# A change to a kernel

A Trainium2 kernel in raw Bass. Each change is traced through the code before it is run; then its result is given, and at the end why.

## The inputs

From the reference program:

~~~python
kernel_name = 'mk_cond_resid_d4_seqx_r8_8c8696'
~~~

The reference program's inputs, by name, type and shape:

~~~text
x: float32 [8, 256, 128]
cond_8: float32 [8, 8]
L0_cond_weight: float32 [8, 128, 128]
L0_cond_mask: float32 [128, 128]
L0_cond_bias: float32 [128]
L1_cond_W_base: float32 [128, 128]
L1_cond_b_base: float32 [128]
L1_cond_As: float32 [8, 16, 128]
L1_cond_Bs: float32 [8, 128, 16]
L2_cond_skill_gate: float32 [8, 128, 512]
L2_cond_skill_up: float32 [8, 128, 512]
L2_cond_skill_down: float32 [8, 512, 128]
L2_cond_shared_gate: float32 [128, 512]
L2_cond_shared_up: float32 [128, 512]
L2_cond_shared_down: float32 [512, 128]
L3_cond_W_up: float32 [8, 256, 128]
L3_cond_b_up: float32 [8, 256]
L3_cond_W_gate: float32 [8, 256, 128]
L3_cond_b_gate: float32 [8, 256]
L3_cond_W_down: float32 [8, 128, 256]
L3_cond_b_down: float32 [8, 128]
~~~

## The kernel

This version passes the check below. Parts that the changes do not touch are left out, as marked.

~~~python
from contextlib import ExitStack
import numpy as np
import concourse.bass as bass
from concourse import mybir
F32 = mybir.dt.float32
F32R = mybir.dt.float32r
I32 = mybir.dt.int32
ALU = mybir.AluOpType
ACT = mybir.ActivationFunctionType
AX_X = mybir.AxisListType.X
P = 128
B, S, D = 8, 256, 128
E = 8
RANK = 16
LORA_SCALE = 32.0 / RANK
I_MOE = 512
H_L3 = 256
TOKENS = B * S
PAIR = 2 * S
PAIRS = B // 2
SLAB = 3 * 256
SLAB_GU = 512
WIDE = 2 * SLAB_GU + 256
RAW_AT = SLAB_GU
DOWN_AT = 2 * SLAB_GU
HALVES = I_MOE // 256
SLABS_EXPERTS = E * HALVES
SLABS_L3 = E
MOE_LAYER_SCALE = 1.0 / 12
TBLK = D // RANK
UNITS_SHARED = PAIRS * 4
UNITS_ROUTED = B * 4
PREPS = UNITS_ROUTED + B
R0 = UNITS_SHARED
T0 = UNITS_SHARED + UNITS_ROUTED
W_SLOTS = 4
H_SLOTS = 4
DOWN_LAG = 3
ACC_AT = 2
ACC_BIAS = 2
WARM_UP = 4
HI_UNIT = {2: 0, 3: 1, 5: 2, 6: 3, 8: 4, 9: 5, 10: 6, 11: 7}
X2_AFTER_UNIT = {0: 1, 3: 2, 5: 3}
HI_L3_Q = {2 * e + 2: e for e in range(E)}
LO_L3_Q = {4 * k + 5: k for k in range(E // 2)}
BIAS_POOL_Q = 1
BIAS_DVE_Q = 8
POOL_SUMS = (0, 1, 2, 4)
FINISHED = (3, 5, 6, 7)
DMA = 16
C_COND = 0
C_ROW = C_COND + B * E
C_DIAG = C_ROW + B
C_RANK = C_DIAG + B * RANK
C_VECS = C_RANK + E
C_W = C_VECS + 2 + 5 * E
C_COLS = C_W + 4 * P
def build(nc, x_first, first_in, second_in, third_in, x_rest, slabs_moe, slabs_l3, slabs_shared, outT):
    with ExitStack() as ctx:
        def sb(name, shape, dt=F32):
            return ctx.enter_context(nc.sbuf_tensor(name, shape, dt))
        def bank(name):
            return ctx.enter_context(nc.psum_tensor(name, [P, 512], F32))
        def sem(name):
            return ctx.enter_context(nc.semaphore(name))
# ... lines 66 to 68 left out
        taken = [0]
        def early(*shape):
            n = int(np.prod(shape))
            at = taken[0]
            taken[0] += n
            part = scratch[:, at:at + n]
            return part if len(shape) == 1 else part.rearrange("p (a b) -> p a b", b=shape[1])
        x_res = sb("x_res", [P, TOKENS])
        cond_all = sb("cond_all", [P, C_COLS])
        second_sb = early(6, P)
        third_sb = early(4, P)
        zeros = early(S)
        cond_sb = cond_all[:, C_COND:C_ROW].rearrange("p (b e) -> p b e", e=E)
        cond_row = cond_all[:, C_ROW:C_DIAG]
        y_diag = cond_all[:, C_DIAG:C_RANK]
        rank_e = cond_all[:, C_RANK:C_VECS]
        lora_bT, mask = second_sb[:, 4, :], second_sb[:, 5, :]
        lora_a, w_baseT, ident, lora_aT = (third_sb[:, k, :] for k in range(4))
        w_l0_parts = [cond_all[:, C_W:C_COLS].rearrange("p (k o) -> p k o", o=P), second_sb[:, 0:4, :]]
        bias_l0, bias_l1 = cond_all[:, C_VECS:C_VECS + 1], cond_all[:, C_VECS + 1:C_VECS + 2]
        bias_l3 = cond_all[:, C_VECS + 2:C_W].rearrange("p (k e) -> p k e", e=E)
        cond_scaled = sb("cond_scaled", [P, B])
        lora_bw = early(B, P)
        base_i = early(P)
        a_bias_y = sb("a_bias_y", [P, B])
        w0_b = early(B, P)
        r1_b = early(B, P)
        m_b = early(B, P)
        c_b = sb("c_b", [P, B])
# ... lines 98 to 122 left out
        dn_hi = sb("dn_hi", [P, W_SLOTS, 256], F32R)
        dn_lo = sb("dn_lo", [P, W_SLOTS, 256], F32R)
        h_act = sb("h_act", [P, 2, 512])
        h_hi = sb("h_hi", [P, H_SLOTS, 512], F32R)
        h_lo = sb("h_lo", [P, H_SLOTS, 512], F32R)
        out_part = sb("out_part", [P, 2, S])
        table_first = sb("table_first", [P, 2])
        gate_ps = [bank("gate0"), bank("gate1")]
        up_ps = [bank("up0"), bank("up1"), bank("up2"), bank("up3")]
        acc_ps = ctx.enter_context(nc.psum_tensor("acc", [P, 2 * 512], F32))
        l3_up = [up_ps[0], up_ps[1], up_ps[3]]
        last_gate = [gate_ps[1][:, 0:S], gate_ps[0][:, 0:S]]
        last_up = [up_ps[1][:, 0:S], acc_ps[:, 512 + S:1024]]
        m_banks = [gate_ps[0][:, 0:S], gate_ps[1][:, 0:S], up_ps[1][:, 0:S], acc_ps[:, S:2 * S]]
        d_first, d_second, d_third, d_x, d_x_rest = (
            sem(n) for n in ("d_first", "d_second", "d_third", "d_x", "d_x_rest"))
        d_expert = [sem(f"d_expert{e}") for e in range(E)]
        d_l3 = [sem(f"d_l3_{k}") for k in range(E // 2)]
        d_gu = [sem(f"d_gu{k}") for k in range(W_SLOTS)]
        moe_hi, moe_lo = sem("moe_hi"), sem("moe_lo")
        l3_hi, l3_lo = sem("l3_hi"), sem("l3_lo")
        d_shared = [sem("d_shared0"), sem("d_shared1")]
        d_out = sem("d_out")
        dve_step, zeros_ready = sem("dve_step"), sem("zeros_ready")
        scaled_ready, bias_prod_ready = sem("scaled_ready"), sem("bias_prod_ready")
        bw_ready, base_ready = sem("bw_ready"), sem("base_ready")
# ... lines 149 to 153 left out
        w0_sum, lora_sum = sem("w0_sum"), sem("lora_sum")
        w0_ready, r1_ready = sem("w0_ready"), sem("r1_ready")
        m_sum, m_ready = sem("m_sum"), sem("m_ready")
        a_bias_sum, a_bias_ready, c_sum = sem("a_bias_sum"), sem("a_bias_ready"), sem("c_sum")
        x2_first_sum, x2_sum, x2_ready, x2_hi_half, x2_hi, x2_lo = (
            sem(n) for n in ("x2_first_sum", "x2_sum", "x2_ready", "x2_hi_half", "x2_hi", "x2_lo"))
        shift_ready, exp_ready, table_ready = sem("shift_ready"), sem("exp_ready"), sem("table_ready")
# ... lines 161 to 164 left out
        down_done = sem("down_done")
        acc_read = sem("acc_read")
        wd_hi_done, wd_lo_done = sem("wd_hi_done"), sem("wd_lo_done")
        biased, summed, finished = sem("biased"), sem("summed"), sem("finished")
        x3_hi, x3_lo = sem("x3_hi"), sem("x3_lo")
        block = ctx.enter_context(nc.Block())
        def acc(group, n):
            return acc_ps[:, bass.ds((group % 2) * 512, n)]
        def l3_acc(t):
            return (acc(0, S), acc(1, S), up_ps[2][:, 0:S], acc(0, S), up_ps[3][:, 0:S], gate_ps[1][:, 0:S],
                    gate_ps[0][:, 0:S], up_ps[0][:, 0:S])[t]
        def slab_of(engine, q):
            return engine.value_load(slab_at[0:1, bass.ds(q, 1)], min_val=0,
                                     max_val=(SLABS_EXPERTS + SLABS_L3 - 1) * WIDE)
        def slab_cols(at, offset, n):
            return slabs_flat[:, bass.ds(at + offset, n)]
        def hi_part(first, n):
            return slabs[:, first:first + n, 0:SLAB_GU]
        def raw_part(first, n):
            return slabs[:, first:first + n, RAW_AT:RAW_AT + SLAB_GU]
        def x2_ps(b):
            if b < 2:
                return up_ps[2 + b][:, 0:S]
            return acc_ps[:, 512 + (b % 2) * S:512 + (b % 2 + 1) * S]
        def h_of(u):
            return up_ps[u % 4][:] if u < T0 else l3_up[(u - T0) % 3][:]
        def rows(ap, b):
            return ap.unsqueeze(1).to_broadcast([P, b, ap.shape[-1]])
        slabs_flat = slabs[:].rearrange("p s w -> p (s w)")
        @block.sync
        def _(sp):
            sp.dma_start(cond_all[:, :], first_in).then_inc(d_first, DMA)
            sp.dma_start(second_sb[:, :, :], second_in).then_inc(d_second, DMA)
            sp.dma_start(third_sb[:, :, :], third_in).then_inc(d_third, DMA)
            sp.dma_start(x_res[:, 0:PAIR], x_first).then_inc(d_x, DMA)
            sp.dma_start(sh_raw[:, 0:SLAB], slabs_shared[0]).then_inc(d_shared[0], DMA)
            sp.dma_start(sh_raw[:, SLAB:], slabs_shared[1]).then_inc(d_shared[1], DMA)
            sp.dma_start(x_res[:, PAIR:], x_rest).then_inc(d_x_rest, DMA)
            for e in range(E):
                sp.dma_start(slabs[:, 2 * e:2 * e + 2, RAW_AT:], slabs_moe[:, 2 * e:2 * e + 2, :]).then_inc(d_expert[e], DMA)
            for k in range(E // 2):
                if k == 1:
                    sp.wait_ge(x2_sum, PAIRS - 1)
                first = SLABS_EXPERTS + 2 * k
                sp.dma_start(slabs[:, first:first + 2, RAW_AT:], slabs_l3[:, 2 * k:2 * k + 2, :]).then_inc(d_l3[k], DMA)
            sp.wait_ge(table_ready, 1)
            sp.wait_ge(moe_lo, E)
            for q in range(PREPS):
                if q == UNITS_ROUTED:
# ... lines 214 to 219 left out
            for t in (0, 1, 2, 3, 5, 6, 7):
                if t in POOL_SUMS:
                    sp.wait_ge(summed, POOL_SUMS.index(t) + 1)
                else:
                    sp.wait_ge(finished, FINISHED.index(t) + 1)
                at = slice(t * S, (t + 1) * S)
                sp.dma_start(outT[:, at], x_res[:, at]).then_inc(d_out, DMA)
            sp.wait_ge(d_out, B * DMA)
        @block.tensor
        def _(pe):
            def mm(out, lhsT, rhs, start, stop):
                return nc.tensor.matmul(out, lhsT, rhs, start=start, stop=stop)
            def split_product(out, a_hi, a_lo, b_hi, b_lo, start=True, stop=True):
                mm(out, a_hi, b_hi, start, False)
                mm(out, a_hi, b_lo, False, False)
                return mm(out, a_lo, b_hi, False, stop)
            pe.wait_ge(zeros_ready, 1)
            for _ in range(WARM_UP):
                mm(acc_ps[:, 0:S], zeros[:, 0:P], zeros[:], True, True)
            for k in range(2):
                pe.wait_ge((d_first, d_second)[k], DMA)
                for i in range(4):
                    last = mm(up_ps[2 + k][:, i * P:(i + 1) * P], w_l0_parts[k][:, i, :], y_diag, True, True)
                last.then_inc(w0_sum, 1)
            pe.wait_ge(d_third, DMA)
            def lora(out, first_b, n):
                mm(out, lora_a, lora_bw[:, first_b:first_b + n, :].rearrange("p b o -> p (b o)"),
                   True, True).then_inc(lora_sum, 1)
            pe.wait_ge(bw_ready, 1)
            lora(gate_ps[0][:, 0:S], 0, 2)
            mm(acc_ps[:, 512:512 + B], lora_aT, bias_l0.to_broadcast([P, B]), True, True).then_inc(a_bias_sum, 1)
            pe.wait_ge(bw_ready, 2)
            lora(gate_ps[1][:], 2, 4)
            def matrix(p):
                pe.wait_ge(r1_ready, (1, 3, 3, 3)[p])
                pe.wait_ge(w0_ready, 2)
                if p == 3:
                    pe.wait_ge(acc_read, ACC_BIAS)
                for b in (2 * p, 2 * p + 1):
                    at = (b % 2) * P
                    last = mm(m_banks[p][:, at:at + P], w0_b[:, b, :], r1_b[:, b, :], True, True)
                last.then_inc(m_sum, 1)
            matrix(0)
            pe.wait_ge(bw_ready, 3)
            lora(up_ps[1][:, 0:S], 6, 2)
            pe.wait_ge(base_ready, 1)
            pe.wait_ge(a_bias_ready, 1)
            mm(acc_ps[:, 0:B], base_i[:], bias_l0.to_broadcast([P, B]), True, False)
            mm(acc_ps[:, 0:B], lora_bT, a_bias_y[:], False, True).then_inc(c_sum, 1)
            pe.wait_ge(d_x, DMA)
            def first_x2():
                pe.wait_ge(m_ready, 1)
                for b in range(2):
                    mm(x2_ps(b), m_b[:, b, :], x_res[:, b * S:(b + 1) * S], True, True).then_inc(x2_first_sum, 1)
            def x2(p):
                pe.wait_ge(m_ready, p + 1)
                pe.wait_ge(d_x_rest, DMA)
                if p == 1:
                    pe.wait_ge(a_bias_ready, 1)
                else:
                    pe.wait_ge(x2_ready, p)
                    pe.wait_ge(x2_lo, p)
                for k in range(2):
                    b = 2 * p + k
                    last = mm(x2_ps(b), m_b[:, b, :],
                              x_res[:, b * S:(b + 1) * S], True, True)
                last.then_inc(x2_sum, 1)
            def gate_free(u):
                if u >= 2:
                    pe.wait_ge(act_done, u - 1 if u <= T0 + 1 else T0 + 2 * (u - 1 - T0))
            def up_free(u):
                if u in (2, 3):
                    pe.wait_ge(x2_ready, 1)
                    pe.wait_ge(x2_lo, 1)
                elif u >= T0:
                    pe.wait_ge(h_lo_done, (T0 - 3, T0 - 2, T0)[u - T0] if u < T0 + 3 else u - 2)
                elif u >= 4:
                    pe.wait_ge(h_lo_done, u - 3)
            def up_bank(u):
                return up_ps[u % 4] if u < T0 else l3_up[(u - T0) % 3]
            def shared_up(p, c):
                u = 4 * p + c
                gate_free(u)
                up_free(u)
                at = (c // 2) * SLAB + (c % 2) * P
                tok = bass.ds(p * PAIR, PAIR)
                for out, off, done in ((gate_ps[c % 2], 0, gate_ready), (up_ps[c], 256, up_ready)):
                    w = slice(at + off, at + off + P)
                    split_product(out[:], sh_hi[:, w], sh_lo[:, w], x_hi[:, tok], x_lo[:, tok]).then_inc(done, 1)
            def first_shared_up():
# ... lines 310 to 318 left out
                for out, w, done in parts:
                    mm(out[:], sh_hi[:, w], x_lo[:, 0:PAIR], False, True).then_inc(done, 1)
            def hidden_split(u):
                pe.wait_ge(h_hi_done, u + 1)
                pe.wait_ge(h_lo_done, u + 1)
            def acc_bank_free(group):
                pe.wait_ge(acc_read, group + 1)
            def shared_down(p, c):
                u = 4 * p + c
                hidden_split(u)
                if c == 0:
                    acc_bank_free(p)
                if u == 0:
                    pe.wait_ge(m_ready, PAIRS)
                if u == 4:
                    pe.wait_ge(x2_ready, PAIRS)
                    pe.wait_ge(x2_lo, PAIRS)
                at = (c // 2) * SLAB + SLAB_GU + (c % 2) * P
                w = slice(at, at + P)
                split_product(acc(p, 512), sh_hi[:, w], sh_lo[:, w], h_hi[:, c, :], h_lo[:, c, :],
                              c == 0, c == 3).then_inc(down_done, 1)
            def weights_here(q):
                pe.wait_ge(d_gu[q % W_SLOTS], (q // W_SLOTS + 1) * DMA)
            def gate_up_split(q, off):
                slot = q % W_SLOTS
                return (w_gu[:, slot, off:off + P], w_gu[:, slot, SLAB_GU + off:SLAB_GU + off + P])
# ... lines 345 to 354 left out
            def slab_down(u, q, out, start, stop):
                hidden_split(u)
                pe.wait_ge(wd_hi_done, q + 1)
                pe.wait_ge(wd_lo_done, q + 1)
                for c in range(2):
                    w = slice(c * P, (c + 1) * P)
                    h = slice(c * S, (c + 1) * S)
                    last = split_product(out, dn_hi[:, q % W_SLOTS, w], dn_lo[:, q % W_SLOTS, w],
                                         h_hi[:, u % H_SLOTS, h], h_lo[:, u % H_SLOTS, h],
                                         start and c == 0, stop and c == 1)
                last.then_inc(down_done, 1)
            def routed_down(q):
                b, j = q // 4, q % 4
                if j == 0:
                    acc_bank_free(PAIRS + b)
                slab_down(R0 + q, q, acc(b, S), j == 0, j == 3)
            first_x2()
            matrix(1)
            matrix(2)
# ... lines 374 to 377 left out
            for u in range(1, UNITS_SHARED):
                p, c = u // 4, u % 4
                if p == 0:
                    pe.wait_ge(sh_hi_ready, c // 2 + 1)
                    pe.wait_ge(sh_lo_ready, c // 2 + 1)
                    pe.wait_ge(m_ready, 3)
                if c == 0:
                    pe.wait_ge(x2_hi, p + 1)
                    pe.wait_ge(x2_lo, p + 1)
# ... lines 387 to 450 left out
        def _(act):
# ... lines 452 to 455 left out
            for group in ((0, 1), (2, 3, 4, 5), (6, 7)):
                for b in group:
                    last = nc.scalar.activation(lora_bw[:, b], lora_bT, ACT.Identity, scale=cond_scaled[:, b:b + 1])
                last.then_inc(bw_ready, 1)
            def round_shared(k):
                act.wait_ge(d_shared[k], DMA)
                at = slice(k * SLAB, (k + 1) * SLAB)
                nc.scalar.activation(sh_hi[:, at], sh_raw[:, at], ACT.Copy).then_inc(sh_hi_ready, 1)
            def round_x2(p):
                act.wait_ge(x2_sum, p)
                for b in (2 * p, 2 * p + 1):
                    last = nc.scalar.activation(x_hi[:, b * S:(b + 1) * S], x2_ps(b), ACT.Identity, bias=c_b[:, b:b + 1])
                last.then_inc(x2_hi, 1)
            round_shared(0)
            act.wait_ge(top2_ready, 1)
            act.wait_ge(zeros_ready, 2)
            nc.scalar.activation(exp_pick[:], shift_pick[:], ACT.Exp).then_inc(second_ready, 1)
            nc.scalar.activation(table_first[:, 0:1], cond_sb[:, 0, 0:1], ACT.Gelu_apprx_tanh)
            act.wait_ge(x2_first_sum, 1)
            act.wait_ge(acc_read, ACC_BIAS)
            nc.scalar.activation(x_hi[:, 0:S], x2_ps(0), ACT.Identity, bias=c_b[:, 0:1]).then_inc(x2_hi_half, 1)
            round_shared(1)
            def gelu(u):
                act.wait_ge(gate_ready, u + 1)
                if u >= 2:
                    act.wait_ge(prod_done, u - 1)
                nc.scalar.activation(h_act[:, u % 2, :], gate_ps[u % 2][:], ACT.Gelu_apprx_tanh).then_inc(act_done, 1)
            def round_h(u):
                act.wait_ge(prod_done, u + 1)
                if u >= H_SLOTS:
                    act.wait_ge(down_done, u + 1 - H_SLOTS)
                nc.scalar.activation(h_hi[:, u % H_SLOTS, :], h_of(u), ACT.Copy).then_inc(h_hi_done, 1)
            def round_expert(e):
                act.wait_ge(d_expert[e], DMA)
                nc.scalar.activation(hi_part(2 * e, 2).bitcast(F32R), raw_part(2 * e, 2), ACT.Copy).then_inc(moe_hi, 1)
            def round_l3(e):
                act.wait_ge(d_l3[e // 2], DMA)
                first = SLABS_EXPERTS + e
                nc.scalar.activation(hi_part(first, 1).bitcast(F32R), raw_part(first, 1), ACT.Copy).then_inc(l3_hi, 1)
            def round_down(q):
                at = slab_of(act, q)
                if q >= W_SLOTS:
                    act.wait_ge(down_done, R0 + q - W_SLOTS + 1)
                nc.scalar.activation(dn_hi[:, q % W_SLOTS, :], slab_cols(at, DOWN_AT, 256),
                                     ACT.Copy).then_inc(wd_hi_done, 1)
# ... lines 501 to 515 left out
            def add_bias(t):
                act.wait_ge(down_done, T0 + t + 1)
                if POOL_SUMS.index(t) >= 2:
                    act.wait_ge(summed, POOL_SUMS.index(t) - 1)
                nc.scalar.activation(out_part[:, POOL_SUMS.index(t) % 2, :], l3_acc(t), ACT.Identity,
                                     bias=bias_b[:, 4, t:t + 1]).then_inc(biased, 1)
# ... lines 522 to 553 left out
        def _(pool):
            steps = [0]
            def then(ins):
                steps[0] += 1
                ins.then_inc(pool_step, 1)
                pool.wait_ge(pool_step, steps[0])
            def over_e(ap):
                return ap.unsqueeze(2).to_broadcast([P, B, E])
            def lo_shared(k):
                at = slice(k * SLAB, (k + 1) * SLAB)
                pool.wait_ge(d_shared[k], DMA)
                pool.wait_ge(sh_hi_ready, k + 1)
                nc.gpsimd.tensor_tensor(sh_lo[:, at], sh_raw[:, at],
                                        sh_hi[:, at].bitcast(F32), ALU.subtract).then_inc(sh_lo_ready, 1)
            pool.wait_ge(top1_ready, 1)
            nc.gpsimd.tensor_tensor(shifted[:], cond_sb, over_e(top1[:]), ALU.subtract).then_inc(shift_ready, 1)
            pool.wait_ge(d_third, DMA)
            nc.gpsimd.tensor_tensor(base_i[:], ident, w_baseT, ALU.add).then_inc(base_ready, 1)
            pool.wait_ge(hit_ready, 1)
            nc.gpsimd.tensor_tensor(key[:], hit[:, 1], rows(rank_e, B), ALU.mult).then_inc(key_ready, 1)
            lo_shared(0)
            pool.wait_ge(first_ready, 1)
            table = slab_at[0:1, 0:UNITS_ROUTED].rearrange("p (b k h) -> p k b h", k=2, h=HALVES)
            for k in range(2):
# ... lines 578 to 580 left out
            nc.gpsimd.tensor_scalar(slab_at[0:1, UNITS_ROUTED:], first[0:1, 0], -float(WIDE),
                                    float((SLABS_EXPERTS + E) * WIDE), ALU.mult, ALU.add).then_inc(table_ready, 1)
            lo_shared(1)
            pool.wait_ge(second_ready, 1)
# ... lines 585 to 597 left out
            def lo_down(q):
                at = slab_of(pool, q)
                pool.wait_ge(wd_hi_done, q + 1)
                nc.gpsimd.tensor_tensor(dn_lo[:, q % W_SLOTS, :], slab_cols(at, DOWN_AT, 256),
                                        dn_hi[:, q % W_SLOTS, :].bitcast(F32), ALU.subtract).then_inc(wd_lo_done, 1)
            def lo_x3(b):
                pool.wait_ge(x3_hi, b + 1)
                at = slice(b * S, (b + 1) * S)
                nc.gpsimd.tensor_tensor(x_lo[:, at], x_res[:, at], x_hi[:, at].bitcast(F32),
                                        ALU.subtract).then_inc(x3_lo, 1)
            def lo_l3(k):
                pool.wait_ge(l3_hi, 2 * k + 2)
                first = SLABS_EXPERTS + 2 * k
                nc.gpsimd.tensor_tensor(raw_part(first, 2).bitcast(F32R), raw_part(first, 2), hi_part(first, 2),
                                        ALU.subtract).then_inc(l3_lo, 1)
# ... lines 613 to 623 left out
            def add_residual(t):
                pool.wait_ge(biased, POOL_SUMS.index(t) + 1)
                at = slice(t * S, (t + 1) * S)
                nc.gpsimd.tensor_tensor(x_res[:, at], out_part[:, POOL_SUMS.index(t) % 2, :], x_res[:, at],
                                        ALU.add).then_inc(summed, 1)
# ... lines 629 to 636 left out
        def _(dve):
            V = nc.vector
            steps = [0]
            def then(ins):
                steps[0] += 1
                ins.then_inc(dve_step, 1)
                dve.wait_ge(dve_step, steps[0])
            def over_e(ap):
                return ap.unsqueeze(2).to_broadcast([P, B, E])
            def choose_biases():
                then(V.tensor_reduce(bias_b[:], bias_prod[:], AX_X, ALU.add))
            V.memset(zeros[:], 0.0).then_inc(zeros_ready, 1)
            V.memset(shift_pick[:, 0], 0.0).then_inc(zeros_ready, 1)
            dve.wait_ge(d_first, DMA)
            V.tensor_scalar(cond_scaled[:], cond_row, LORA_SCALE, None, ALU.mult).then_inc(scaled_ready, 1)
            V.tensor_reduce(top1[:], cond_sb, AX_X, ALU.max).then_inc(top1_ready, 1)
            dve.wait_ge(top1_ready, 1)
            then(V.tensor_tensor(hit[:, 0], cond_sb, over_e(top1[:]), ALU.is_equal))
            then(V.tensor_tensor(key[:], hit[:, 0], rows(rank_e, B), ALU.mult))
            then(V.tensor_reduce(first[:, 0], key[:], AX_X, ALU.max))
            then(V.tensor_tensor(one_hot[:], rows(rank_e, B), over_e(first[:, 0]), ALU.is_equal))
            dve.wait_ge(d_second, DMA)
            def mask_w0(k):
                dve.wait_ge(w0_sum, k + 1)
                kk = slice(4 * k, 4 * k + 4)
                V.tensor_tensor(
                    w0_b[:].rearrange("o b (k t) -> o k b t", t=RANK)[:, kk],
                    up_ps[2 + k][:].rearrange("o (k b t) -> o k b t", k=4, t=RANK),
                    mask.rearrange("o (k t) -> o k t", t=RANK)[:, kk].unsqueeze(2).to_broadcast([P, 4, B, RANK]),
                    ALU.mult).then_inc(w0_ready, 1)
            mask_w0(0)
            dve.wait_ge(shift_ready, 1)
            then(V.scalar_tensor_tensor(rest[:], one_hot[:], -3.0e38, shifted[:], ALU.mult, ALU.add))
            V.tensor_reduce(shift_pick[:, 1], rest[:], AX_X, ALU.max).then_inc(top2_ready, 1)
            dve.wait_ge(top2_ready, 1)
            V.tensor_tensor(hit[:, 1], rest[:], over_e(shift_pick[:, 1]), ALU.is_equal).then_inc(hit_ready, 1)
            mask_w0(1)
            dve.wait_ge(base_ready, 1)
            def add_base(k, first_b, n, bank):
                dve.wait_ge(lora_sum, k + 1)
                V.tensor_tensor(r1_b[:, first_b:first_b + n, :], bank.rearrange("c (b o) -> c b o", b=n),
                                rows(base_i[:], n), ALU.add).then_inc(r1_ready, 1)
            def combine(k):
                dve.wait_ge(m_sum, k + 1)
                bb = slice(2 * k, 2 * k + 2)
                V.tensor_tensor(m_b[:, bb, :], m_banks[k].rearrange("c (b o) -> c b o", b=2),
                                r1_b[:, bb, :], ALU.add).then_inc(m_ready, 1)
            add_base(0, 0, 2, gate_ps[0][:, 0:S])
            dve.wait_ge(a_bias_sum, 1)
            V.tensor_tensor(a_bias_y[:], acc_ps[:, 512:512 + B], cond_scaled[:], ALU.mult).then_inc(a_bias_ready, 1)
            add_base(1, 2, 4, gate_ps[1][:])
            dve.wait_ge(r1_ready, 1)
            combine(0)
            add_base(2, 6, 2, up_ps[1][:, 0:S])
            dve.wait_ge(key_ready, 1)
            V.tensor_reduce(first[:, 1], key[:], AX_X, ALU.max).then_inc(first_ready, 1)
            dve.wait_ge(c_sum, 1)
            V.tensor_scalar(c_b[:], acc_ps[:, 0:B], bias_l1, None, ALU.add).then_inc(acc_read, ACC_BIAS)
            dve.wait_ge(acc_read, ACC_BIAS)
            dve.wait_ge(x2_first_sum, 2)
            V.tensor_scalar(x_hi[:, S:2 * S], x2_ps(1), c_b[:, 1:2], None, ALU.add).then_inc(x2_hi, 1)
            def split_x2(p):
                dve.wait_ge(x2_hi, p + 1)
                for b in (2 * p, 2 * p + 1):
                    at = slice(b * S, (b + 1) * S)
                    last = V.scalar_tensor_tensor(x_lo[:, at], x2_ps(b), c_b[:, b:b + 1], x_hi[:, at].bitcast(F32),
                                                  ALU.add, ALU.subtract)
                last.then_inc(x2_lo, 1)
            def keep_x2(p):
                for b in (2 * p, 2 * p + 1):
                    at = slice(b * S, (b + 1) * S)
                    last = V.tensor_scalar(x_res[:, at], x2_ps(b), c_b[:, b:b + 1], None, ALU.add)
                last.then_inc(x2_ready, 1)
            dve.wait_ge(x2_hi_half, 1)
            split_x2(0)
            dve.wait_ge(r1_ready, 3)
            combine(1)
            combine(2)
            keep_x2(0)
            def lo_h(u):
                dve.wait_ge(h_hi_done, u + 1)
                V.tensor_tensor(h_lo[:, u % H_SLOTS, :], h_of(u),
                                h_hi[:, u % H_SLOTS, :].bitcast(F32), ALU.subtract).then_inc(h_lo_done, 1)
            def product(u, weight=None):
                k = u % 2
                dve.wait_ge(act_done, u + 1)
                dve.wait_ge(up_ready, u + 1)
                if weight is None:
                    ins = V.tensor_tensor(h_of(u), h_act[:, k, :], h_of(u), ALU.mult)
                else:
                    ins = V.scalar_tensor_tensor(h_of(u), h_act[:, k, :], weight, h_of(u), ALU.mult, ALU.mult)
                ins.then_inc(prod_done, 1)
            def add_acc(group, n, down):
                at = slice(group * n, (group + 1) * n)
                dve.wait_ge(down_done, down)
                V.tensor_tensor(x_res[:, at], acc(group, n), x_res[:, at], ALU.add).then_inc(acc_read, 1)
            def round_x3(b):
                dve.wait_ge(acc_read, ACC_BIAS + PAIRS + b + 1)
                at = slice(b * S, (b + 1) * S)
                V.tensor_copy(x_hi[:, at], x_res[:, at]).then_inc(x3_hi, 1)
            def weigh():
                dve.wait_ge(exp_ready, 1)
                then(V.tensor_reduce(exp_sum[:], expd[:], AX_X, ALU.add))
                V.reciprocal(exp_sum[:], exp_sum[:]).then_inc(sum_ready, 1)
            def normalise():
                dve.wait_ge(total_ready, 1)
                V.reciprocal(w_sum[:], w_sum[:]).then_inc(scale_ready, 1)
# ... lines 744 to 760 left out
            for q in range(UNITS_ROUTED):
# ... lines 762 to 767 left out
                if j == ACC_AT:
                    if b == 0:
                        add_acc(PAIRS - 1, PAIR, R0)
                    else:
                        add_acc(b - 1, S, R0 + 4 * b)
                if j == 3 and b > 0:
                    round_x3(b - 1)
            def finish(t):
                dve.wait_ge(down_done, T0 + t + 1)
                at = slice(t * S, (t + 1) * S)
                V.scalar_tensor_tensor(x_res[:, at], l3_acc(t), bias_b[:, 4, t:t + 1], x_res[:, at],
                                       ALU.add, ALU.add).then_inc(finished, 1)
            for t in range(B - 1):
                u = T0 + t
                dve.wait_ge(up_ready, u + 1)
                for c in range(2):
                    dve.wait_ge(act_done, T0 + 2 * t + c + 1)
                    at = slice(c * S, (c + 1) * S)
                    last = V.scalar_tensor_tensor(h_of(u)[:, at], h_of(u)[:, at], bias_b[:, 2 + c, t:t + 1],
                                                  h_act[:, t % 2, at], ALU.add, ALU.mult)
                last.then_inc(prod_done, 1)
                lo_h(u - 1)
                if t == ACC_AT:
                    add_acc(B - 1, S, T0)
                if t == ACC_AT + 1:
                    round_x3(B - 1)
            finish(3)
            t = B - 1
            u = T0 + t
            for c in range(2):
                dve.wait_ge(act_done, T0 + 2 * t + c + 1)
                dve.wait_ge(up_ready, u + 1 + c)
                at = slice(c * S, (c + 1) * S)
                V.scalar_tensor_tensor(last_up[c], last_up[c], bias_b[:, 2 + c, t:t + 1],
                                       h_act[:, t % 2, at], ALU.add, ALU.mult).then_inc(prod_done, 1)
                if c == 0:
                    lo_h(u - 1)
# ... lines 805 to 811 left out
def cond_layout(cond, vecs, w_l0):
    p = np.arange(P)
    c = np.zeros((P, C_COLS), np.float32)
    c[:, C_COND:C_ROW] = cond.reshape(1, B * E)
    c[:, C_ROW:C_DIAG] = cond.T[p // RANK]
    diag = c[:, C_DIAG:C_RANK].reshape(P, B, RANK)
    diag[p, :, p % RANK] = cond.T[p // RANK]
    c[:, C_DIAG:C_RANK] = diag.reshape(P, B * RANK)
    c[:, C_RANK:C_VECS] = E - np.arange(E)
    c[:, C_VECS:C_W] = vecs
    c[:, C_W:] = w_l0.reshape(P, 4 * P)
    return c
def kernel(x, cond_8, L0_cond_weight, L0_cond_mask, L0_cond_bias, L1_cond_W_base, L1_cond_b_base,
           L1_cond_As, L1_cond_Bs, L2_cond_skill_gate, L2_cond_skill_up, L2_cond_skill_down,
           L2_cond_shared_gate, L2_cond_shared_up, L2_cond_shared_down, L3_cond_W_up, L3_cond_b_up,
           L3_cond_W_gate, L3_cond_b_gate, L3_cond_W_down, L3_cond_b_down):
    import concourse.bacc as bacc
    from concourse.bass_utils import run_bass_kernel_spmd
    a = np.asarray
    cat = np.concatenate
    def moe_slabs(gate, up, down):
        n = gate.shape[0]
        cols = [w.reshape(n, D, HALVES, 256).transpose(1, 0, 2, 3) for w in (gate, up)]
        rows = down.reshape(n, HALVES, 2, P, D).transpose(3, 0, 1, 2, 4).reshape(P, n, HALVES, 2 * D)
        return cat([*cols, rows], axis=3).reshape(P, n * HALVES, SLAB)
    up3, gate3 = (a(w).transpose(2, 0, 1) for w in (L3_cond_W_up, L3_cond_W_gate))
    down3 = a(L3_cond_W_down).transpose(2, 0, 1).reshape(2, P, E, D).transpose(1, 2, 0, 3).reshape(P, E, 2 * D)
    slabs_moe = moe_slabs(a(L2_cond_skill_gate), a(L2_cond_skill_up), a(L2_cond_skill_down))
    slabs_l3 = cat([up3, gate3, down3], axis=2)
    slabs_shared = moe_slabs(a(L2_cond_shared_gate)[None], a(L2_cond_shared_up)[None],
                             a(L2_cond_shared_down)[None]).reshape(P, HALVES * SLAB)
    w_l0 = a(L0_cond_weight).reshape(E, D, TBLK, RANK).transpose(0, 3, 2, 1).reshape(P, TBLK, D)
    second = cat([w_l0[:, 4:], a(L1_cond_Bs).transpose(0, 2, 1).reshape(P, 1, D), a(L0_cond_mask)[:, None]], axis=1)
    third = np.stack([a(L1_cond_As).reshape(P, D), a(L1_cond_W_base).T, np.eye(P, dtype=np.float32),
                      a(L1_cond_As).reshape(P, D).T], axis=1)
    chunks = [a(v).reshape(E, 2, P).transpose(2, 1, 0).reshape(P, 2 * E) for v in (L3_cond_b_up, L3_cond_b_gate)]
    vecs = cat([a(L0_cond_bias)[:, None], a(L1_cond_b_base)[:, None], *chunks, a(L3_cond_b_down).T], axis=1)
    xT = a(x).transpose(2, 0, 1).reshape(P, TOKENS)
    data = {
        "x_first": xT[:, 0:PAIR], "x_rest": xT[:, PAIR:], "first_in": cond_layout(a(cond_8), vecs, w_l0[:, 0:4]),
        "second_in": second, "third_in": third,
        "slabs_moe": slabs_moe, "slabs_l3": slabs_l3, "slabs_shared": slabs_shared.reshape(P, HALVES, SLAB).transpose(1, 0, 2),
    }
    data = {k: np.ascontiguousarray(v) for k, v in data.items()}
    nc = bacc.Bacc("TRN2", target_bir_lowering=False, num_devices=1, dynamic_dma_scratch_size=1024)
    args = {k: nc.dram_tensor(k, v.shape, F32, kind="ExternalInput").ap() for k, v in data.items()}
    outT = nc.dram_tensor("outT", (P, TOKENS), F32, kind="ExternalOutput").ap()
    build(nc, outT=outT, **args)
    r = run_bass_kernel_spmd(nc, [data], core_ids=[0])
    got = r.results[0]["outT"]
    return np.ascontiguousarray(got.reshape(P, B, S).transpose(1, 2, 0))
~~~

## The check

Each version is built for the chip and then run in the instruction-level simulator with its race detector on. The run must end, and the outputs must be finite and agree with the reference within bounds. A version can fail by a data race, a semaphore race, a deadlock, NaN or inf, wrong values, a read of memory that it has not written, or a refusal by the build. The simulator fills memory that was never written with NaN and refuses most reads of bytes that still belong to an earlier tile.

## Change 1, to the kernel above

~~~diff
--- before.py
+++ after.py
@@ -38,7 +38,7 @@
 DOWN_LAG = 3
 ACC_AT = 2
 ACC_BIAS = 2
-WARM_UP = 4
+WARM_UP = (256, 256, 128)
 HI_UNIT = {2: 0, 3: 1, 5: 2, 6: 3, 8: 4, 9: 5, 10: 6, 11: 7}
 X2_AFTER_UNIT = {0: 1, 3: 2, 5: 3}
 HI_L3_Q = {2 * e + 2: e for e in range(E)}
@@ -54,8 +54,8 @@
 C_RANK = C_DIAG + B * RANK
 C_VECS = C_RANK + E
 C_W = C_VECS + 2 + 5 * E
-C_COLS = C_W + 4 * P
-def build(nc, x_first, first_in, second_in, third_in, x_rest, slabs_moe, slabs_l3, slabs_shared, outT):
+C_COLS = C_W + 2 * P
+def build(nc, x_first, first_in, second_in, third_in, fourth_in, x_rest, slabs_moe, slabs_l3, slabs_shared, outT):
     with ExitStack() as ctx:
         def sb(name, shape, dt=F32):
             return ctx.enter_context(nc.sbuf_tensor(name, shape, dt))
@@ -75,16 +75,19 @@
             return part if len(shape) == 1 else part.rearrange("p (a b) -> p a b", b=shape[1])
         x_res = sb("x_res", [P, TOKENS])
         cond_all = sb("cond_all", [P, C_COLS])
-        second_sb = early(6, P)
+        second_sb = early(5, P)
         third_sb = early(4, P)
-        zeros = early(S)
+        fourth_sb = early(3, P)
+        zeros = early(P)
         cond_sb = cond_all[:, C_COND:C_ROW].rearrange("p (b e) -> p b e", e=E)
         cond_row = cond_all[:, C_ROW:C_DIAG]
         y_diag = cond_all[:, C_DIAG:C_RANK]
         rank_e = cond_all[:, C_RANK:C_VECS]
-        lora_bT, mask = second_sb[:, 4, :], second_sb[:, 5, :]
-        lora_a, w_baseT, ident, lora_aT = (third_sb[:, k, :] for k in range(4))
-        w_l0_parts = [cond_all[:, C_W:C_COLS].rearrange("p (k o) -> p k o", o=P), second_sb[:, 0:4, :]]
+        lora_bT, mask, lora_a = second_sb[:, 4, :], third_sb[:, 2, :], third_sb[:, 3, :]
+        w_baseT, ident, lora_aT = (fourth_sb[:, k, :] for k in range(3))
+        w_l0_blocks = [cond_all[:, C_W + k * P:C_W + (k + 1) * P] for k in range(2)]
+        w_l0_blocks += [second_sb[:, k, :] for k in range(4)]
+        w_l0_blocks += [third_sb[:, k, :] for k in range(2)]
         bias_l0, bias_l1 = cond_all[:, C_VECS:C_VECS + 1], cond_all[:, C_VECS + 1:C_VECS + 2]
         bias_l3 = cond_all[:, C_VECS + 2:C_W].rearrange("p (k e) -> p k e", e=E)
         cond_scaled = sb("cond_scaled", [P, B])
@@ -123,8 +126,8 @@
         dn_hi = sb("dn_hi", [P, W_SLOTS, 256], F32R)
         dn_lo = sb("dn_lo", [P, W_SLOTS, 256], F32R)
         h_act = sb("h_act", [P, 2, 512])
-        h_hi = sb("h_hi", [P, H_SLOTS, 512], F32R)
-        h_lo = sb("h_lo", [P, H_SLOTS, 512], F32R)
+        h_pair = sb("h_pair", [P, H_SLOTS, 2, 512], F32R)
+        h_hi, h_lo = h_pair[:, :, 0, :], h_pair[:, :, 1, :]
         out_part = sb("out_part", [P, 2, S])
         table_first = sb("table_first", [P, 2])
         gate_ps = [bank("gate0"), bank("gate1")]
@@ -133,16 +136,17 @@
         l3_up = [up_ps[0], up_ps[1], up_ps[3]]
         last_gate = [gate_ps[1][:, 0:S], gate_ps[0][:, 0:S]]
         last_up = [up_ps[1][:, 0:S], acc_ps[:, 512 + S:1024]]
-        m_banks = [gate_ps[0][:, 0:S], gate_ps[1][:, 0:S], up_ps[1][:, 0:S], acc_ps[:, S:2 * S]]
-        d_first, d_second, d_third, d_x, d_x_rest = (
-            sem(n) for n in ("d_first", "d_second", "d_third", "d_x", "d_x_rest"))
+        m_first_banks = [up_ps[0][:, 0:P], gate_ps[0][:, 0:P]]
+        m_banks = [None, gate_ps[1][:, 0:S], up_ps[1][:, 0:S], acc_ps[:, S:2 * S]]
+        d_first, d_second, d_third, d_fourth, d_x, d_x_rest = (
+            sem(n) for n in ("d_first", "d_second", "d_third", "d_fourth", "d_x", "d_x_rest"))
         d_expert = [sem(f"d_expert{e}") for e in range(E)]
         d_l3 = [sem(f"d_l3_{k}") for k in range(E // 2)]
         d_gu = [sem(f"d_gu{k}") for k in range(W_SLOTS)]
         moe_hi, moe_lo = sem("moe_hi"), sem("moe_lo")
         l3_hi, l3_lo = sem("l3_hi"), sem("l3_lo")
         d_shared = [sem("d_shared0"), sem("d_shared1")]
-        d_out = sem("d_out")
+        d_out, half_added = sem("d_out"), sem("half_added")
         dve_step, zeros_ready = sem("dve_step"), sem("zeros_ready")
         scaled_ready, bias_prod_ready = sem("scaled_ready"), sem("bias_prod_ready")
         bw_ready, base_ready = sem("bw_ready"), sem("base_ready")
@@ -154,6 +158,7 @@
         w0_sum, lora_sum = sem("w0_sum"), sem("lora_sum")
         w0_ready, r1_ready = sem("w0_ready"), sem("r1_ready")
         m_sum, m_ready = sem("m_sum"), sem("m_ready")
+        r1_first, m_first_sum, m_first = sem("r1_first"), sem("m_first_sum"), sem("m_first")
         a_bias_sum, a_bias_ready, c_sum = sem("a_bias_sum"), sem("a_bias_ready"), sem("c_sum")
         x2_first_sum, x2_sum, x2_ready, x2_hi_half, x2_hi, x2_lo = (
             sem(n) for n in ("x2_first_sum", "x2_sum", "x2_ready", "x2_hi_half", "x2_hi", "x2_lo"))
@@ -196,6 +201,7 @@
             sp.dma_start(cond_all[:, :], first_in).then_inc(d_first, DMA)
             sp.dma_start(second_sb[:, :, :], second_in).then_inc(d_second, DMA)
             sp.dma_start(third_sb[:, :, :], third_in).then_inc(d_third, DMA)
+            sp.dma_start(fourth_sb[:, :, :], fourth_in).then_inc(d_fourth, DMA)
             sp.dma_start(x_res[:, 0:PAIR], x_first).then_inc(d_x, DMA)
             sp.dma_start(sh_raw[:, 0:SLAB], slabs_shared[0]).then_inc(d_shared[0], DMA)
             sp.dma_start(sh_raw[:, SLAB:], slabs_shared[1]).then_inc(d_shared[1], DMA)
@@ -234,32 +240,42 @@
                 mm(out, a_hi, b_lo, False, False)
                 return mm(out, a_lo, b_hi, False, stop)
             pe.wait_ge(zeros_ready, 1)
-            for _ in range(WARM_UP):
-                mm(acc_ps[:, 0:S], zeros[:, 0:P], zeros[:], True, True)
-            for k in range(2):
-                pe.wait_ge((d_first, d_second)[k], DMA)
-                for i in range(4):
-                    last = mm(up_ps[2 + k][:, i * P:(i + 1) * P], w_l0_parts[k][:, i, :], y_diag, True, True)
-                last.then_inc(w0_sum, 1)
-            pe.wait_ge(d_third, DMA)
+            for n in WARM_UP:
+                mm(acc_ps[:, 0:n], zeros[:], zeros[:, 0:1].to_broadcast([P, n]), True, True)
+            for k in range(TBLK):
+                if k == 0:
+                    pe.wait_ge(d_first, DMA)
+                elif k == 2:
+                    pe.wait_ge(d_second, DMA)
+                elif k == 6:
+                    pe.wait_ge(d_third, DMA)
+                block_sum = mm(up_ps[2 + k // 4][:, (k % 4) * P:(k % 4 + 1) * P], w_l0_blocks[k], y_diag, True, True)
+                if k % 4 == 3:
+                    block_sum.then_inc(w0_sum, 1)
             def lora(out, first_b, n):
                 mm(out, lora_a, lora_bw[:, first_b:first_b + n, :].rearrange("p b o -> p (b o)"),
                    True, True).then_inc(lora_sum, 1)
             pe.wait_ge(bw_ready, 1)
             lora(gate_ps[0][:, 0:S], 0, 2)
+            pe.wait_ge(d_fourth, DMA)
             mm(acc_ps[:, 512:512 + B], lora_aT, bias_l0.to_broadcast([P, B]), True, True).then_inc(a_bias_sum, 1)
             pe.wait_ge(bw_ready, 2)
             lora(gate_ps[1][:], 2, 4)
+            def first_matrix():
+                pe.wait_ge(w0_ready, 2)
+                for b in range(2):
+                    pe.wait_ge(r1_first, b + 1)
+                    mm(m_first_banks[b], w0_b[:, b, :], r1_b[:, b, :], True, True).then_inc(m_first_sum, 1)
             def matrix(p):
-                pe.wait_ge(r1_ready, (1, 3, 3, 3)[p])
-                pe.wait_ge(w0_ready, 2)
+                pe.wait_ge(r1_ready, 2)
+                pe.wait_ge(w0_ready, 4)
                 if p == 3:
                     pe.wait_ge(acc_read, ACC_BIAS)
                 for b in (2 * p, 2 * p + 1):
                     at = (b % 2) * P
                     last = mm(m_banks[p][:, at:at + P], w0_b[:, b, :], r1_b[:, b, :], True, True)
                 last.then_inc(m_sum, 1)
-            matrix(0)
+            first_matrix()
             pe.wait_ge(bw_ready, 3)
             lora(up_ps[1][:, 0:S], 6, 2)
             pe.wait_ge(base_ready, 1)
@@ -268,11 +284,12 @@
             mm(acc_ps[:, 0:B], lora_bT, a_bias_y[:], False, True).then_inc(c_sum, 1)
             pe.wait_ge(d_x, DMA)
             def first_x2():
-                pe.wait_ge(m_ready, 1)
+                pe.wait_ge(w0_ready, 4)
                 for b in range(2):
+                    pe.wait_ge(m_first, b + 1)
                     mm(x2_ps(b), m_b[:, b, :], x_res[:, b * S:(b + 1) * S], True, True).then_inc(x2_first_sum, 1)
             def x2(p):
-                pe.wait_ge(m_ready, p + 1)
+                pe.wait_ge(m_ready, p)
                 pe.wait_ge(d_x_rest, DMA)
                 if p == 1:
                     pe.wait_ge(a_bias_ready, 1)
@@ -329,7 +346,7 @@
                 if c == 0:
                     acc_bank_free(p)
                 if u == 0:
-                    pe.wait_ge(m_ready, PAIRS)
+                    pe.wait_ge(m_ready, PAIRS - 1)
                 if u == 4:
                     pe.wait_ge(x2_ready, PAIRS)
                     pe.wait_ge(x2_lo, PAIRS)
@@ -367,7 +384,20 @@
                 b, j = q // 4, q % 4
                 if j == 0:
                     acc_bank_free(PAIRS + b)
-                slab_down(R0 + q, q, acc(b, S), j == 0, j == 3)
+                hidden_split(R0 + q)
+                pe.wait_ge(wd_hi_done, q + 1)
+                pe.wait_ge(wd_lo_done, q + 1)
+                slot = (R0 + q) % H_SLOTS
+                def both(c, start, stop):
+                    w, h = slice(c * P, (c + 1) * P), slice(c * S, (c + 1) * S)
+                    return mm(acc(b, 512), dn_hi[:, q % W_SLOTS, w], h_pair[:, slot, :, h], start, stop)
+                def low(c):
+                    w, h = slice(c * P, (c + 1) * P), slice(c * S, (c + 1) * S)
+                    mm(acc(b, S), dn_lo[:, q % W_SLOTS, w], h_hi[:, slot, h], False, False)
+                both(0, j == 0, False)
+                low(0)
+                low(1)
+                both(1, False, j == 3).then_inc(down_done, 1)
             first_x2()
             matrix(1)
             matrix(2)
@@ -380,7 +410,7 @@
                 if p == 0:
                     pe.wait_ge(sh_hi_ready, c // 2 + 1)
                     pe.wait_ge(sh_lo_ready, c // 2 + 1)
-                    pe.wait_ge(m_ready, 3)
+                    pe.wait_ge(m_ready, 2)
                 if c == 0:
                     pe.wait_ge(x2_hi, p + 1)
                     pe.wait_ge(x2_lo, p + 1)
@@ -466,11 +496,11 @@
                 for b in (2 * p, 2 * p + 1):
                     last = nc.scalar.activation(x_hi[:, b * S:(b + 1) * S], x2_ps(b), ACT.Identity, bias=c_b[:, b:b + 1])
                 last.then_inc(x2_hi, 1)
-            round_shared(0)
             act.wait_ge(top2_ready, 1)
             act.wait_ge(zeros_ready, 2)
             nc.scalar.activation(exp_pick[:], shift_pick[:], ACT.Exp).then_inc(second_ready, 1)
             nc.scalar.activation(table_first[:, 0:1], cond_sb[:, 0, 0:1], ACT.Gelu_apprx_tanh)
+            round_shared(0)
             act.wait_ge(x2_first_sum, 1)
             act.wait_ge(acc_read, ACC_BIAS)
             nc.scalar.activation(x_hi[:, 0:S], x2_ps(0), ACT.Identity, bias=c_b[:, 0:1]).then_inc(x2_hi_half, 1)
@@ -567,7 +597,7 @@
                                         sh_hi[:, at].bitcast(F32), ALU.subtract).then_inc(sh_lo_ready, 1)
             pool.wait_ge(top1_ready, 1)
             nc.gpsimd.tensor_tensor(shifted[:], cond_sb, over_e(top1[:]), ALU.subtract).then_inc(shift_ready, 1)
-            pool.wait_ge(d_third, DMA)
+            pool.wait_ge(d_fourth, DMA)
             nc.gpsimd.tensor_tensor(base_i[:], ident, w_baseT, ALU.add).then_inc(base_ready, 1)
             pool.wait_ge(hit_ready, 1)
             nc.gpsimd.tensor_tensor(key[:], hit[:, 1], rows(rank_e, B), ALU.mult).then_inc(key_ready, 1)
@@ -655,43 +685,49 @@
             then(V.tensor_tensor(key[:], hit[:, 0], rows(rank_e, B), ALU.mult))
             then(V.tensor_reduce(first[:, 0], key[:], AX_X, ALU.max))
             then(V.tensor_tensor(one_hot[:], rows(rank_e, B), over_e(first[:, 0]), ALU.is_equal))
-            dve.wait_ge(d_second, DMA)
-            def mask_w0(k):
+            dve.wait_ge(d_third, DMA)
+            def mask_w0(k, first_b, n):
                 dve.wait_ge(w0_sum, k + 1)
                 kk = slice(4 * k, 4 * k + 4)
                 V.tensor_tensor(
-                    w0_b[:].rearrange("o b (k t) -> o k b t", t=RANK)[:, kk],
-                    up_ps[2 + k][:].rearrange("o (k b t) -> o k b t", k=4, t=RANK),
-                    mask.rearrange("o (k t) -> o k t", t=RANK)[:, kk].unsqueeze(2).to_broadcast([P, 4, B, RANK]),
+                    w0_b[:].rearrange("o b (k t) -> o k b t", t=RANK)[:, kk, first_b:first_b + n],
+                    up_ps[2 + k][:].rearrange("o (k b t) -> o k b t", k=4, t=RANK)[:, :, first_b:first_b + n],
+                    mask.rearrange("o (k t) -> o k t", t=RANK)[:, kk].unsqueeze(2).to_broadcast([P, 4, n, RANK]),
                     ALU.mult).then_inc(w0_ready, 1)
-            mask_w0(0)
+            mask_w0(0, 0, 2)
             dve.wait_ge(shift_ready, 1)
             then(V.scalar_tensor_tensor(rest[:], one_hot[:], -3.0e38, shifted[:], ALU.mult, ALU.add))
             V.tensor_reduce(shift_pick[:, 1], rest[:], AX_X, ALU.max).then_inc(top2_ready, 1)
             dve.wait_ge(top2_ready, 1)
             V.tensor_tensor(hit[:, 1], rest[:], over_e(shift_pick[:, 1]), ALU.is_equal).then_inc(hit_ready, 1)
-            mask_w0(1)
+            mask_w0(1, 0, 2)
             dve.wait_ge(base_ready, 1)
             def add_base(k, first_b, n, bank):
                 dve.wait_ge(lora_sum, k + 1)
                 V.tensor_tensor(r1_b[:, first_b:first_b + n, :], bank.rearrange("c (b o) -> c b o", b=n),
                                 rows(base_i[:], n), ALU.add).then_inc(r1_ready, 1)
             def combine(k):
-                dve.wait_ge(m_sum, k + 1)
+                dve.wait_ge(m_sum, k)
                 bb = slice(2 * k, 2 * k + 2)
                 V.tensor_tensor(m_b[:, bb, :], m_banks[k].rearrange("c (b o) -> c b o", b=2),
                                 r1_b[:, bb, :], ALU.add).then_inc(m_ready, 1)
-            add_base(0, 0, 2, gate_ps[0][:, 0:S])
+            dve.wait_ge(lora_sum, 1)
+            for b in range(2):
+                V.tensor_tensor(r1_b[:, b, :], gate_ps[0][:, b * P:(b + 1) * P], base_i[:], ALU.add).then_inc(r1_first, 1)
             dve.wait_ge(a_bias_sum, 1)
             V.tensor_tensor(a_bias_y[:], acc_ps[:, 512:512 + B], cond_scaled[:], ALU.mult).then_inc(a_bias_ready, 1)
+            mask_w0(0, 2, 6)
+            dve.wait_ge(r1_first, 2)
+            for b in range(2):
+                dve.wait_ge(m_first_sum, b + 1)
+                V.tensor_tensor(m_b[:, b, :], m_first_banks[b], r1_b[:, b, :], ALU.add).then_inc(m_first, 1)
+            mask_w0(1, 2, 6)
             add_base(1, 2, 4, gate_ps[1][:])
-            dve.wait_ge(r1_ready, 1)
-            combine(0)
+            dve.wait_ge(c_sum, 1)
+            V.tensor_scalar(c_b[:], acc_ps[:, 0:B], bias_l1, None, ALU.add).then_inc(acc_read, ACC_BIAS)
             add_base(2, 6, 2, up_ps[1][:, 0:S])
             dve.wait_ge(key_ready, 1)
             V.tensor_reduce(first[:, 1], key[:], AX_X, ALU.max).then_inc(first_ready, 1)
-            dve.wait_ge(c_sum, 1)
-            V.tensor_scalar(c_b[:], acc_ps[:, 0:B], bias_l1, None, ALU.add).then_inc(acc_read, ACC_BIAS)
             dve.wait_ge(acc_read, ACC_BIAS)
             dve.wait_ge(x2_first_sum, 2)
             V.tensor_scalar(x_hi[:, S:2 * S], x2_ps(1), c_b[:, 1:2], None, ALU.add).then_inc(x2_hi, 1)
@@ -709,7 +745,7 @@
                 last.then_inc(x2_ready, 1)
             dve.wait_ge(x2_hi_half, 1)
             split_x2(0)
-            dve.wait_ge(r1_ready, 3)
+            dve.wait_ge(r1_ready, 2)
             combine(1)
             combine(2)
             keep_x2(0)
@@ -730,6 +766,12 @@
                 at = slice(group * n, (group + 1) * n)
                 dve.wait_ge(down_done, down)
                 V.tensor_tensor(x_res[:, at], acc(group, n), x_res[:, at], ALU.add).then_inc(acc_read, 1)
+            def add_halves(b, down):
+                at = slice(b * S, (b + 1) * S)
+                dve.wait_ge(down_done, down)
+                V.tensor_tensor(x_res[:, at], acc(b, 512)[:, S:2 * S], x_res[:, at], ALU.add).then_inc(half_added, 1)
+                dve.wait_ge(half_added, b + 1)
+                V.tensor_tensor(x_res[:, at], acc(b, S), x_res[:, at], ALU.add).then_inc(acc_read, 1)
             def round_x3(b):
                 dve.wait_ge(acc_read, ACC_BIAS + PAIRS + b + 1)
                 at = slice(b * S, (b + 1) * S)
@@ -769,7 +811,7 @@
                     if b == 0:
                         add_acc(PAIRS - 1, PAIR, R0)
                     else:
-                        add_acc(b - 1, S, R0 + 4 * b)
+                        add_halves(b - 1, R0 + 4 * b)
                 if j == 3 and b > 0:
                     round_x3(b - 1)
             def finish(t):
@@ -788,7 +830,7 @@
                 last.then_inc(prod_done, 1)
                 lo_h(u - 1)
                 if t == ACC_AT:
-                    add_acc(B - 1, S, T0)
+                    add_halves(B - 1, T0)
                 if t == ACC_AT + 1:
                     round_x3(B - 1)
             finish(3)
@@ -819,7 +861,7 @@
     c[:, C_DIAG:C_RANK] = diag.reshape(P, B * RANK)
     c[:, C_RANK:C_VECS] = E - np.arange(E)
     c[:, C_VECS:C_W] = vecs
-    c[:, C_W:] = w_l0.reshape(P, 4 * P)
+    c[:, C_W:] = w_l0.reshape(P, 2 * P)
     return c
 def kernel(x, cond_8, L0_cond_weight, L0_cond_mask, L0_cond_bias, L1_cond_W_base, L1_cond_b_base,
            L1_cond_As, L1_cond_Bs, L2_cond_skill_gate, L2_cond_skill_up, L2_cond_skill_down,
@@ -841,15 +883,16 @@
     slabs_shared = moe_slabs(a(L2_cond_shared_gate)[None], a(L2_cond_shared_up)[None],
                              a(L2_cond_shared_down)[None]).reshape(P, HALVES * SLAB)
     w_l0 = a(L0_cond_weight).reshape(E, D, TBLK, RANK).transpose(0, 3, 2, 1).reshape(P, TBLK, D)
-    second = cat([w_l0[:, 4:], a(L1_cond_Bs).transpose(0, 2, 1).reshape(P, 1, D), a(L0_cond_mask)[:, None]], axis=1)
-    third = np.stack([a(L1_cond_As).reshape(P, D), a(L1_cond_W_base).T, np.eye(P, dtype=np.float32),
-                      a(L1_cond_As).reshape(P, D).T], axis=1)
+    as_, base = a(L1_cond_As).reshape(P, D), a(L1_cond_W_base).T
+    second = cat([w_l0[:, 2:6], a(L1_cond_Bs).transpose(0, 2, 1).reshape(P, 1, D)], axis=1)
+    third = cat([w_l0[:, 6:], a(L0_cond_mask)[:, None], as_[:, None]], axis=1)
+    fourth = np.stack([base, np.eye(P, dtype=np.float32), as_.T], axis=1)
     chunks = [a(v).reshape(E, 2, P).transpose(2, 1, 0).reshape(P, 2 * E) for v in (L3_cond_b_up, L3_cond_b_gate)]
     vecs = cat([a(L0_cond_bias)[:, None], a(L1_cond_b_base)[:, None], *chunks, a(L3_cond_b_down).T], axis=1)
     xT = a(x).transpose(2, 0, 1).reshape(P, TOKENS)
     data = {
-        "x_first": xT[:, 0:PAIR], "x_rest": xT[:, PAIR:], "first_in": cond_layout(a(cond_8), vecs, w_l0[:, 0:4]),
-        "second_in": second, "third_in": third,
+        "x_first": xT[:, 0:PAIR], "x_rest": xT[:, PAIR:], "first_in": cond_layout(a(cond_8), vecs, w_l0[:, 0:2]),
+        "second_in": second, "third_in": third, "fourth_in": fourth,
         "slabs_moe": slabs_moe, "slabs_l3": slabs_l3, "slabs_shared": slabs_shared.reshape(P, HALVES, SLAB).transpose(1, 0, 2),
     }
     data = {k: np.ascontiguousarray(v) for k, v in data.items()}
~~~

### Trace

**Step 1. Hunks in order.**
- `WARM_UP` becomes (256, 256, 128), `C_COLS` loses 2P columns, and `build` gains `fourth_in`.
- The inputs are repacked: `second_sb` has 5 blocks, `third_sb` 4, the new `fourth_sb` 3, and `zeros` is P wide. `w_l0_blocks` spans three tensors.
- `h_hi` and `h_lo` become views of `h_pair`.
- `m_first_banks` is up0 and gate0. New semaphores: d_fourth, half_added, r1_first, m_first_sum, m_first.
- PE: new W0 loop, `first_matrix`, shifted thresholds on r1_ready, w0_ready and m_ready, and a four-matmul `routed_down`.
- ACT: `round_shared(0)` moves later. Pool: waits d_fourth.
- DVE: masks split by batch, r1, m and c_b reordered, and `add_halves` added.
- Host: packing to match.

**Step 2. Does each input arrive under its new name?** `second` is w_l0[:,2:6] plus Bs, 5 blocks. `third` is w_l0[:,6:], mask, As, 4 blocks. `fourth` is base, eye, As.T, 3 blocks. `cond_layout` receives w_l0[:,0:2], which is 2P columns. The list of views gives blocks 0–1 from cond_all, 2–5 from second, 6–7 from third. PE waits at k = 0, 2 and 6, exactly where the source changes. `lora_a` is in third, already awaited at k = 6. `lora_aT` follows `pe.wait_ge(d_fourth, DMA)`. Pool awaits d_fourth before `ident, w_baseT`. DVE's only operand from these tensors is `mask`, now third, and its wait is `d_third`. ACT's `lora_bT` stays in second; its wait is in the omitted lines and untouched. The names and waits match.

**Step 3. Scratch.** Early totals were 6+4+2+8+1+8+8+8 = 45P among the printed ones; now 5+4+3+1+8+1+24 = 46P. The size of `scratch` is omitted, so no total can be formed; growth is 128 columns, and cond_all shrinks by 256. Reuse is guarded by `sp.wait_ge(x2_sum, PAIRS - 1)`. By x2(3), PE has awaited d_second, d_third, d_fourth, w0_ready 4, m_first 2 and m_ready 3. The last covers DVE's final read of r1_b. Pool's read of fourth_sb reaches PE through base_ready.

**Step 4. Warm-up.** The stationary operand is zeros [P,128], and the moving one is `zeros[:, 0:1].to_broadcast([P, n])`, the form already used with bias_l0. Memset precedes by zeros_ready. No fault.

**Step 5. W0 and masks.** k = 3 and k = 7 increment w0_sum to 1 and 2. `mask_w0(0,0,2)` reads up2 while PE writes up3: different banks. w0_ready on DVE runs 1 = (half 0, b 0–1), 2 = (half 1, b 0–1), 3 = (half 0, b 2–7), 4 = (half 1, b 2–7). `first_matrix` uses b 0–1 after 2, and `matrix` uses the rest after 4. Slice shapes are [P,4,n,16] on all three operands. Who next writes up2 and up3? `first_x2`, behind `pe.wait_ge(w0_ready, 4)`, so the late mask reads are finished.

**Step 6. first_matrix banks.** b = 0 writes up0 after r1_first 1, while DVE may still be reading gate0 for b = 1: separate banks. b = 1 writes gate0 after r1_first 2, when both gate0 reads are complete. DVE reads up0 at m_first_sum 1 and gate0 at 2. Can unit 0 then overwrite up0 or gate0 too early? Its PE code follows `first_x2`, which awaited m_first 2. DVE reads its own r1_b after `dve.wait_ge(r1_first, 2)`.

**Step 7. Shifted counts.** r1_ready is now raised twice (b 2–5, b 6–7). `matrix` waits for 2, so gate1's and up1's lora sums have been read before being overwritten. m_sum: matrix(1) gives 1, combine(1) waits 1; the third gives 3 for combine(3), whose call is omitted. m_ready: x2(1) waits 1, x2(2) waits 2, x2(3) waits 3. Unit 1 waits 2, covering gate1 and up1. shared_down at u = 0 waits 3, covering acc columns S:2S. Each threshold is one lower, matching the removed `add_base(0, ...)`, `matrix(0)` and combine(0).

**Step 8. Can the reordered queues lock?** DVE: mask halves, r1_first (needs lora_sum 1 and base_ready), a_bias_y, mask(0,2,6), m_first (needs first_matrix), mask(1,2,6), add_base(1), c_b (needs c_sum), add_base(2). PE: lora 0, a_bias, lora 1, first_matrix, lora 2, c_sum, first_x2. first_matrix needs only w0_ready 2 and r1_first 2, both earlier on DVE. c_sum needs a_bias_ready, earlier than its DVE wait. first_x2 needs w0_ready 4 and m_first 2, which DVE reaches without it. ACT's round_shared(0) now follows top2_ready; DVE reaches that from shift_ready, which Pool issues before lo_shared(0). There is no cycle.

**Step 9. c_b.** acc bank 0 is read after c_sum. matrix(3) writes bank 0 only after acc_read 2, and ACT awaits it too. The move retains both waits.

**Step 10. routed_down arithmetic.** `both(c)` moves h_pair[:, slot, :, h], 2×256 = 512 columns, into a 512-column output: one bank, the PSUM limit in the Trainium skill. Columns 0:S receive hi·hi, S:2S receive hi·lo. `low` adds lo·hi to 0:S with start False. The first is `both(0, j == 0, ...)`, whose start covers the whole bank, so no column inherits old sums. Batch 0: q = 0 starts, q = 3 ends. The same three products as split_product emerge after adding halves. Is a three-dimensional moving operand with a flat output accepted? Element counts agree and later dims are steps inside a partition, as the SBUF page allows; no printed line refuses it, though it is the newest form.

**Step 11. h_pair.** ACT and DVE write h_hi[:, slot, :] and h_lo[:, slot, :], disjoint 512-element runs. In `routed_down` PE reads both after `hidden_split`. Reuse is gated by down_done, incremented on `both(1)`, the last matmul, which completes last as PE is in order.

**Step 12. add_halves.** For b = 0: down_done ≥ R0+4, add columns S:2S, half_added 1 is awaited, then add columns 0:S and raise acc_read. b = 3 awaits half_added 4, and b = 7 (called at t = 2) awaits 8. The wait protects x_res between the two DVE instructions. acc_read goes up once per group, only on the second read, so `acc_bank_free(PAIRS + b)` still means that group two back was fully read: b = 2 needs 7 = 2+4+1. round_x3(b) waits 2+4+b+1, the completed sum.

**Step 13. Tail banks.** Group 7 now fills columns 512+S:1024, which `last_up[1]` uses at t = 7; add_halves(7) comes at t = 2. l3_down and last_gate_up are omitted; the semaphore they would rely on retains its meaning.

**Step 14. Weighing.** Nothing found is a fault. The riskiest new access is first_matrix writing gate0 over r1's source, closed by `pe.wait_ge(r1_first, b + 1)`; next is the 512-wide accumulation, closed by the acc_read increment on the second add. Residual doubt lies in the unseen scratch size and the builder's view of the 3-D moving operand. The forecast is a pass.

Verdict before the run: it passes the check (chance of passing: 83 in 100).

### Result

The version passed the check. It also gave the right result on a Trainium2 chip.

## Why change 1 passed

A near version failed with a data race:

~~~text
PsumBankConflict: PSUM bank conflict (core 0): PE WRITE(gate0) and the earlier DVE READ(gate0) both use PSUM bank 0, partitions 0-31, and nothing orders them: the earlier instruction is DVE instruction #15 and engine PE is only synchronized with DVE instructions through #14.
Prior Instruction I-3853 : DVE TensorTensor out=[dt.float32@slabs_set+28288:[[30720, 128], [1, 128]]] in=[dt.float32@gate0_set+128:[[512, 128], [1, 128]], dt.float32@slabs_set+27008:[[30720, 128], [1, 128]]] op=AluOpType.add  update:S[r1_first]++1
[cut]
~~~

From that version to this one:

~~~diff
--- before.py
+++ after.py
@@ -137,5 +137,6 @@
         last_gate = [gate_ps[1][:, 0:S], gate_ps[0][:, 0:S]]
         last_up = [up_ps[1][:, 0:S], acc_ps[:, 512 + S:1024]]
-        m_banks = [gate_ps[0][:, 0:S], gate_ps[1][:, 0:S], up_ps[1][:, 0:S], acc_ps[:, S:2 * S]]
+        m_first_banks = [up_ps[0][:, 0:P], gate_ps[0][:, 0:P]]
+        m_banks = [None, gate_ps[1][:, 0:S], up_ps[1][:, 0:S], acc_ps[:, S:2 * S]]
         d_first, d_second, d_third, d_fourth, d_x, d_x_rest = (
             sem(n) for n in ("d_first", "d_second", "d_third", "d_fourth", "d_x", "d_x_rest"))
@@ -265,5 +266,5 @@
                 for b in range(2):
                     pe.wait_ge(r1_first, b + 1)
-                    mm(m_banks[0][:, b * P:(b + 1) * P], w0_b[:, b, :], r1_b[:, b, :], True, True).then_inc(m_first_sum, 1)
+                    mm(m_first_banks[b], w0_b[:, b, :], r1_b[:, b, :], True, True).then_inc(m_first_sum, 1)
             def matrix(p):
                 pe.wait_ge(r1_ready, 2)
@@ -284,4 +285,5 @@
             pe.wait_ge(d_x, DMA)
             def first_x2():
+                pe.wait_ge(w0_ready, 4)
                 for b in range(2):
                     pe.wait_ge(m_first, b + 1)
@@ -719,5 +721,5 @@
             for b in range(2):
                 dve.wait_ge(m_first_sum, b + 1)
-                V.tensor_tensor(m_b[:, b, :], m_banks[0][:, b * P:(b + 1) * P], r1_b[:, b, :], ALU.add).then_inc(m_first, 1)
+                V.tensor_tensor(m_b[:, b, :], m_first_banks[b], r1_b[:, b, :], ALU.add).then_inc(m_first, 1)
             mask_w0(1, 2, 6)
             add_base(1, 2, 4, gate_ps[1][:])
~~~

The tightest place is `first_matrix`. It writes the product of batch b as soon as `pe.wait_ge(r1_first, b + 1)` holds, so for b = 0 DVE may still be reading `gate0` for batch 1. `m_first_banks = [up_ps[0][:, 0:P], gate_ps[0][:, 0:P]]` makes this safe: product 0 goes to `up0`, and `gate0` is written only once both reads have raised `r1_first` to 2.

The near version put both products in `gate0` through `m_banks[0]`. Its message names DVE instruction #15, which reads `gate0_set+128` and updates `r1_first`: the batch 1 add. PE was synchronized only through #14, so the clashing write is the batch 0 product. The columns do not matter. The Trainium skill says that a TensorE write and a VectorE read collide when they touch the same bank and quadrant at once, disjoint columns included; the message applies the same rule to two accesses that nothing orders.

Separate banks also keep DVE's read of product 0 apart from PE's write of product 1.

A second order is held by `pe.wait_ge(w0_ready, 4)` in `first_x2`. `mask_w0(1, 2, 6)` reads `up3` after `m_first` is raised, and `x2_ps(1)` is `up3`. Without that wait, as in the near version, nothing orders the two (not run; the run stopped at `gate0`).

The trace in hindsight. The forecast was right. Step 6 decided it: product 0 in `up0` while DVE reads `gate0`, product 1 only after `r1_first` 2. Step 5 closed the `up2`/`up3` reuse with `w0_ready` 4.



Step 14 credits only the `r1_first` wait. That wait suffices for product 1, but the near version had it too; product 0 is protected by the bank choice given in step 6.

The pass settles step 3's unseen scratch size and step 10's doubt about the moving operand `h_pair[:, slot, :, h]`, which the build accepted. The chip's right result supports the values. Step 13, and step 6's claim about unit 0, rested partly on left-out lines.

To carry over. When a per-tensor handoff between DVE and PE is split into per-batch handoffs, check for each early PE write whether DVE still reads any column of the same PSUM bank, and move the write to another bank or wait for the last read. Then check that later reads moved past the old semaphore still precede the bank's next writer.
